# A change to a kernel

A Trainium2 kernel in raw Bass. Each change is traced through the code before it is run; then its result is given, and at the end why.

## The inputs

From the reference program:

~~~python
kernel_name = 'mk_xattn_ffn_d2_seqx_r8_9a0997'
~~~

The reference program's inputs, by name, type and shape:

~~~text
x: float32 [8, 256, 128]
ctx_1024: float32 [8, 256, 128]
L0_xattn_wq: float32 [128, 128]
L0_xattn_bq: float32 [128]
L0_xattn_wk: float32 [128, 128]
L0_xattn_bk: float32 [128]
L0_xattn_wv: float32 [128, 128]
L0_xattn_bv: float32 [128]
L0_xattn_wo: float32 [128, 128]
L0_xattn_bo: float32 [128]
L0_ffn_w1: float32 [512, 128]
L0_ffn_conv_w: float32 [512, 1, 3]
L0_ffn_conv_b: float32 [512]
L0_ffn_w2: float32 [128, 512]
L1_xattn_Wq: float32 [128, 1024]
L1_xattn_bq: float32 [1024]
L1_xattn_Wk: float32 [128, 1024]
L1_xattn_bk: float32 [1024]
L1_xattn_Wv: float32 [128, 1024]
L1_xattn_bv: float32 [1024]
L1_xattn_Wo: float32 [1024, 128]
L1_xattn_bo: float32 [128]
L1_ffn_gate_kernel: float32 [128, 16]
L1_ffn_gate_bias: float32 [16]
L1_ffn_w_gate: float32 [16, 128, 64]
L1_ffn_w_up: float32 [16, 128, 64]
L1_ffn_w_down: float32 [16, 64, 128]
L1_ffn_sw_gate: float32 [128, 128]
L1_ffn_sw_up: float32 [128, 128]
L1_ffn_sw_down: float32 [128, 128]
~~~

## The kernel

This version passes the check below. Parts that the changes do not touch are left out, as marked.

~~~python
from contextlib import ExitStack
import numpy as np
import concourse.bass as bass
from concourse import mybir
F32 = mybir.dt.float32
BF16 = mybir.dt.bfloat16
ALU = mybir.AluOpType
ACT = mybir.ActivationFunctionType
AX = mybir.AxisListType
P = 128
B, S = 8, 256
T = S // P
H0, D0 = 16, 8
WIN = 64
NB = S // WIN
KEYS = 2 * WIN
QT = 32
KT = WIN + QT
HG = 4
PARTS = 3
COMBOS = [(0, 0), (0, 1), (1, 0), (0, 2), (2, 0), (1, 1)]
ROWS = len(COMBOS) * D0
# ... lines 23 to 28 stand in the diff
RING = 3
AHEAD = 5
TOPK, GROUPS, TOPG, GSCALE = 4, 4, 2, 2.5
EG = E // GROUPS
LN_EPS, Q_EPS = 1e-5, 1e-5
# ... lines 34 to 38 left out
SCALE1 = float(D1) ** -0.5
INPUTS = ["x", "ctx", "ctxT", "w0", "columns", "bo", "w1", "w2", "Wq", "Wk", "Wv", "Wo", "bo1",
          "gk", "gb", "mg", "mu", "md"]
COUNT = {"x_in": 16, "ctxT_in": 16, "ctx_in": 16, "qk_rows": 16 * 2 * len(COMBOS), "max_rows": 32, "out_st": 16,
         "xres": 1, "xnT_ps": 1, "xnT_sb": 1, "qk_ps": 1, "qk_sb": 4, "split_r": 1, "split_mid": 1, "parts": 1,
         "v_ps": 1, "v_sb": 1, "s_ps": 8, "rowmax": 8, "maxT_ps": 1, "max_hi": 1, "max_lo": 1,
         "st_ps": 8, "probs": 8, "pv_ps": NB, "rden": 2, "o_div": 2, "op_ps": 1, "x1": 1, "x1_kept": 1,
         "q1_max": 1, "q1_clip": 1, "q1_rec": 1, "q1_s": 1, "q1_inv": 1, "q1_big": 2, "q1_int": 1, "q1T_ps": 1, "q1b_ps": 1,
# ... lines 47 to 53 stand in the diff
for _p in ("l1", "l2", "l3", "l4"):
    COUNT.update({_p + "_st": T, _p + "_mv": T, _p + "_ve": 1, _p + "_rs": 1, _p + "_xn": T})
def layers_kernel(nc, a, out):
    ctx = ExitStack()
    with ctx:
        def sb(name, shape, dt=F32):
            return ctx.enter_context(nc.sbuf_tensor(name, shape, dt))
        def ps(name, shape, dt=F32):
            return ctx.enter_context(nc.psum_tensor(name, shape, dt))
        sem = {n: ctx.enter_context(nc.semaphore(n)) for n in COUNT}
        loaded = {n: ctx.enter_context(nc.semaphore("ld_" + n)) for n in ("l0", "queries", "keys", "ffn", "l1", "sums", "moe")}
        s_fill = ctx.enter_context(nc.semaphore("s_fill"))
        s_const = ctx.enter_context(nc.semaphore("s_const"))
        s_setv = ctx.enter_context(nc.semaphore("s_setv"))
        s_setp = ctx.enter_context(nc.semaphore("s_setp"))
# ... lines 69 to 75 stand in the diff
                if b >= 0:
                    eng.wait_ge(sem[name], b * n + (n if k is None else k + 1))
            else:
                eng.wait_ge(sem[name], b * n + (n if k is None else k + 1))
        w0 = sb("w0_s", [P, 4, P])
        wq, wk, wv, wo = (w0[:, i, :] for i in range(4))
        columns = sb("columns_s", [P, 3 + 4 * HC + 3 * C1])
# ... lines 83 to 87 left out
        bo, bo1 = sb("bo_s", [P, P]), sb("bo1_s", [P, P])
        w1, w2 = sb("w1_s", [P, HC * P]), sb("w2_s", [P, HC * P])
        w1q, w2q = sb("w1q", [P, HC * P], BF16), sb("w2q", [P, HC * P], BF16)
# ... lines 91 to 102 stand in the diff
        mask_s = sb("mask_s", [P, T, KT], BF16)
        mask_t = sb("mask_t", [P, 2, WIN], BF16)
        denom = sb("denom", [P, HG, HG * D0])
        pick = sb("pick", [96, EC, 2, M1], BF16)
        mhalf, eps = sb("mhalf", [P, T]), sb("eps", [P, T])
# ... lines 108 to 110 left out
        ctxT = sb("ctxT_s", [P, WIN + S])
        ctx_all = sb("ctx_all", [P, B, S])
        xn = {p: sb(p + "_xn_s", [P, T, P]) for p in ("l1", "l2", "l3", "l4")}
# ... lines 114 to 117 left out
        xnT = sb("xnT", [P, S])
        qk = sb("qk", [P, 2, S])
        rem = sb("rem", [P, 2, S])
        parts = sb("parts_s", [P, PARTS, 2, S], BF16)
        Q = sb("Q", [ROWS + 2, H0, S], BF16)
        K = sb("K", [ROWS + 2, H0, WIN + S], BF16)
        V = sb("V", [P, NB, H0 // HG, HG, HG * D0])
# ... lines 125 to 129 left out
        x1, x1k = sb("x1_s", [P, T, P]), sb("x1k_s", [P, T, P])
# ... lines 131 to 140 left out
        int2 = sb("int2", [P, HC, S], BF16)
        x2 = sb("x2_s", [P, T, P])
        x2res = sb("x2res_s", [P, T, P])
# ... lines 144 to 150 stand in the diff
        x4T = sb("x4T", [P, S])
        lth = sb("lth", [P, T, E])
# ... lines 153 to 160 left out
        cparts = sb("cparts", [P, T, PARTS, 32], BF16)
# ... lines 162 to 167 left out
        A = [ps(f"A{i}", [P, 512]) for i in range(2)]
        O = ps("O", [P, 2, S])
        F = [ps(f"F{i}", [P, 512]) for i in range(2)]
        MB = [ps(f"M{i}", [P, 512]) for i in range(3)]
        R = [MB[0], MB[1], F[0]]
        CB = [MB[2][:, :], O[:, :, :].rearrange("p a s -> p (a s)")]
        Y = F[1]
# ... lines 175 to 180 stand in the diff
        MOE_LOADS = [(gk, "gk"), (mg, "mg"), (mu, "mu"), (md, "md")]
        N_L0 = 16 * 3
        N_FFN = 16 * len(FFN_LOADS)
# ... lines 184 to 191 stand in the diff
                eng.dma_start(t_[tuple([slice(None)] * len(t_.shape))], a[n]).then_inc(loaded[group], 16)
        def wait_made(eng, sem_, steps, name):
            eng.wait_ge(sem_, len(steps) - steps[::-1].index(name))
# ... lines 195 to 203 stand in the diff
                have(sp, "xres", b - 1)
                have(sp, "l1_xn", b - 1)
                sp.dma_start(x_s[:, :, :], a["x"][b].rearrange("(t p) d -> p t d", p=P)).then_inc(sem["x_in"], 16)
            def load_ctxT(b):
                have(sp, "v_ps", b - 1)
                sp.dma_start(ctxT[:, WIN:], a["ctxT"][b]).then_inc(sem["ctxT_in"], 16)
            def load_ctx(b):
                have(sp, "g_ps", b - 1)
                sp.dma_start(ctxn[:, :, :], a["ctx"][b].rearrange("(t p) d -> p t d", p=P)).then_inc(sem["ctx_in"], 16)
            def spread_parts(b):
# ... lines 214 to 228 stand in the diff
                    sp.dma_start(Q[ROWS + part:ROWS + part + 1, :, :], nhl[:, part, :]).then_inc(sem["max_rows"], 16)
            def store(b):
# ... lines 231 to 246 stand in the diff
                if nxt2:
                    load_x(t + 2)
                    load_ctxT(t + 2)
                if nxt:
                    load_ctx(t + 1)
                if nxt:
# ... lines 253 to 272 stand in the diff
                iteration(t)
            iteration(B - 2, nxt2=False)
            iteration(B - 1, nxt=False, nxt2=False)
# ... lines 276 to 278 left out
        def _(pool):
            done = [0]
            def step(ins):
                assert done[0] < len(CONSTS)
                done[0] += 1
                ins.then_inc(s_const, 1)
                pool.wait_ge(s_const, done[0])
            def make_idents():
                for m_, name in ((ident, "ident"), (identb, "identb")):
                    wait_made(pool, s_fill, FILLS, name)
                    step(pool.affine_select(out=m_[:, :], in_=m_[:, :], compare_op=ALU.not_equal, fill=1.0, base=0,
                                            pattern=[[-1, P]], channel_multiplier=1))
            def make_masks():
                wait_made(pool, s_fill, FILLS, "mask_s")
# ... lines 293 to 309 left out
            def make_pick():
                wait_made(pool, s_fill, FILLS, "pick")
                for k in range(PARTS):
                    m_ = pick[32 * k:32 * k + 32, :, :, :]
                    step(pool.affine_select(out=m_, in_=m_, compare_op=ALU.is_equal, fill=0.0, base=0,
                                            pattern=[[-2, EC], [-1, 2], [0, M1]], channel_multiplier=1))
                assert done[0] == len(CONSTS), done[0]
            def norm(p, b):
                have(pool, p + "_mv", b)
                pool.tensor_tensor(lve[p][:, :], lmv[p][:, :, 1], eps[:, :], ALU.add).then_inc(sem[p + "_ve"], 1)
                have(pool, p + "_ve", b)
                have(pool, p + "_xn", b - 1)
                pool.tensor_tensor(lrs[p][:, :], lve[p][:, :], mhalf[:, :], ALU.pow).then_inc(sem[p + "_rs"], 1)
            def residual(b):
                have(pool, "x_in", b)
                have(pool, "x1", b - 1)
                pool.tensor_tensor(xres[:, :, :], x_s[:, :, :], bo[:, None, :].broadcast_to([P, T, P]), ALU.add)\
                    .then_inc(sem["xres"], 1)
            def split_rem(b):
                have(pool, "qk_sb", b)
                pool.tensor_tensor(rem[:, :, :], qk[:, :, :], parts[:, 0, :, :], ALU.subtract).then_inc(sem["split_r"], 1)
            def split_low(b):
                have(pool, "split_mid", b)
                pool.tensor_tensor(parts[:, 2, :, :], rem[:, :, :], parts[:, 1, :, :], ALU.subtract)\
                    .then_inc(sem["parts"], 1)
# ... lines 335 to 345 left out
            def iteration(t, stage1=True, stage2=True, nxt=True, nxt2=True):
# ... lines 347 to 355 left out
                if nxt:
                    residual(t + 1)
                if stage2:
# ... lines 359 to 374 stand in the diff
                iteration(t)
            iteration(B - 2, nxt2=False)
            iteration(B - 1, nxt=False, nxt2=False)
            iteration(B, stage1=False, nxt=False, nxt2=False)
        @block.scalar
        def _(act):
# ... lines 381 to 387 stand in the diff
                for high in (True, False):
                    for i, (bias, scale) in enumerate(((bqs[:, :], SCALE0), (bk, 1.0))):
                        nc.scalar.activation(parts[:, 0, i, :] if high else qk[:, i, :],
                                             proj_bank(b)[:, S * i:S * i + S],
                                             ACT.Identity, bias=bias, scale=scale).then_inc(sem["qk_sb"], 1)
            def split_mid(b):
                have(act, "split_r", b)
                nc.scalar.activation(parts[:, 1, :, :], rem[:, :, :], ACT.Copy).then_inc(sem["split_mid"], 1)
            def spread_mid(b, i):
                have(act, "split_mid", b)
                have(act, "st_ps", b - 1)
                c = len(COMBOS) - 1
                dst = Q[D0 * c:D0 * c + D0, :, :] if i == 0 else K[D0 * c:D0 * c + D0, :, WIN:]
                act.dma_start(dst, parts[:, 1, i, :]).then_inc(sem["qk_rows"], 16)
            def exps(b, first, last):
                for k in range(first, last):
                    n = k // 2
                    have(act, "st_ps", b, k)
                    have(act, "pv_ps", b, n - 2) if n >= 2 else have(act, "pv_ps", b - 1, n + 2)
                    nc.scalar.activation(PT[:, n % 2, 8 * (k % 2):8 * (k % 2) + 8, :].rearrange("p h q -> p (h q)"),
                                         A[k % 2][:, :], ACT.Exp).then_inc(sem["probs"], 1)
# ... lines 409 to 435 left out
            def gram(b):
                have(act, "g_ps", b)
                have(act, "p_ps", b - 1)
                nc.scalar.activation(G[:, :], F[0][:, 0:P], ACT.Copy).then_inc(sem["g_sb"], 1)
            def gram_values(b, k):
                have(act, "p_ps", b, k)
                have(act, "m_ps", b - 1)
                nc.scalar.activation(PG[:, 4 * k:4 * k + 4, :].rearrange("p h j -> p (h j)"), F[1 - k % 2][:, :],
                                     ACT.Copy).then_inc(sem["p_sb"], 1)
# ... lines 445 to 452 left out
            def logits(b):
                have(act, "lg_ps", b)
                have(act, "gate", b - 1)
                nc.scalar.activation(lth[:, :, :].rearrange("p t e -> p (t e)"), MB[1][:, 0:T * E], ACT.Tanh,
                                     scale=0.5).then_inc(sem["lg_th"], 1)
# ... lines 458 to 467 left out
            def moe(b):
# ... lines 469 to 472 left out
                nc.scalar.activation(cT[:, :], MB[2][0:96, 0:P].bitcast(BF16), ACT.Copy).then_inc(sem["cT_sb"], 1)
                weights(b, 0)
                weights(b, 1)
                for c in range(AHEAD, MC):
# ... lines 477 to 494 stand in the diff
                if nxt:
                    front(t + 1)
# ... lines 497 to 534 left out
                    experts(t - 1, 1)
                if stage2:
# ... lines 537 to 550 stand in the diff
            iteration(B - 1, nxt=False)
            iteration(B, stage1=False, nxt=False)
        @block.tensor
        def _(pe):
            def front(b):
# ... lines 556 to 562 stand in the diff
                have(pe, "probs", b - 1)
                for n in range(NB):
# ... lines 565 to 567 left out
            def qk_proj(b):
                have(pe, "xnT_sb", b)
                bank = proj_bank(b)
                pe.matmul(bank[:, 0:S], wq, xnT[:, :], start=True, stop=True)
                pe.matmul(bank[:, S:2 * S], wk, ctxT[:, WIN:], start=True, stop=True).then_inc(sem["qk_ps"], 1)
            def row_scores(b, first, last):
                if first == 0:
                    have(pe, "qk_rows", b)
                for k in range(first, last):
                    t, hg = k // 4, k % 4
                    bank = A[(k + 1) % 2]
# ... lines 579 to 594 left out
            def max_rows(b):
                have(pe, "rowmax", b)
                pe.transpose(A[1][0:H0 * T, 0:P], mx[:, :, :].rearrange("p h t -> p (h t)"), ident[:, :])\
                    .then_inc(sem["maxT_ps"], 1)
# ... lines 599 to 613 left out
                last.then_inc(sem["st_ps"], 1)
# ... lines 615 to 632 left out
            def out_proj(b):
                have(pe, "o_div", b)
                for t in range(T):
                    last = pe.matmul(O[:, 0, P * t:P * t + P], oT[:, P * t:P * t + P], wo, start=True, stop=True)
                last.then_inc(sem["op_ps"], 1)
# ... lines 638 to 681 left out
            def gram(b):
# ... lines 683 to 687 left out
                last.then_inc(sem["g_ps"], 1)
            def gram_values(b, k):
# ... lines 690 to 694 left out
                pe.matmul(F[1 - k % 2][:, :], G[:, :], BV[:, 4 * k:4 * k + 4, :], start=True, stop=True)\
                    .then_inc(sem["p_ps"], 1)
            def mix(b, first, last):
                if first == 0:
                    have(pe, "p_sb", b)
                    have(pe, "m_b", b - 1)
# ... lines 701 to 709 stand in the diff
                have(pe, "qk_sb", b + 2) if not isinstance(b, int) or b < B - 2 else None
                for t in range(T):
# ... lines 712 to 730 left out
            def gate_up(b, c):
# ... lines 732 to 737 left out
                bank = R[c % RING]
# ... lines 739 to 803 left out
            def setup_bo():
                pe.matmul(O[:, 0, 0:P], bv.broadcast_to([P, P]), wo, start=True, stop=True).then_inc(s_bias, 1)
            def setup_products(first, last):
                pe.wait_ge(loaded["keys"], 16) if first == 0 else pe.wait_ge(loaded["l1"], N_L1)
# ... lines 808 to 814 stand in the diff
                        c = 4 * (k % 2) + i
                        for odd in range(2):
                            p0 = D1 * odd
                            last = pe.matmul(pair[odd][:, P * i:P * i + P], lhs[p0:p0 + D1, c, :], rhs[p0:p0 + D1, c, :],
                                             start=True, stop=True, skip_group_check=True)
                    last.then_inc(s_setp, 1)
# ... lines 821 to 845 stand in the diff
                    mix(t - 1, 0, 2)
# ... lines 847 to 854 stand in the diff
                if stage1:
                    for k in range(2):
# ... lines 857 to 876 left out
                if stage1:
                    values(t, 2)
                    values(t, 3, 0, 1)
                if stage2:
# ... lines 881 to 888 stand in the diff
                    turn3(t - 1)
                if nxt:
# ... lines 891 to 902 left out
                if stage2:
                    logits(t - 1)
                    gate_up(t - 1, 0)
# ... lines 906 to 931 stand in the diff
            iteration(B - 1, nxt=False)
            iteration(B, stage1=False, nxt=False)
        @block.vector
        def _(dve):
            v = nc.vector
            setv = [0]
            def step(ins):
                setv[0] += 1
                ins.then_inc(s_setv, 1)
            def norm_stats(p, src, b, after=None):
                for t in range(T):
                    if after:
                        have(dve, after, b, t)
                    v.bn_stats(lst[p][:, t, :], src[:, t, :]).then_inc(sem[p + "_st"], 1)
# ... lines 946 to 948 left out
            def norm_apply(p, src, b):
                have(dve, p + "_rs", b)
                for t in range(T):
                    v.tensor_scalar(xn[p][:, t, :], src[:, t, :], lmv[p][:, t, 0:1], lrs[p][:, t:t + 1],
                                    ALU.subtract, ALU.mult).then_inc(sem[p + "_xn"], 1)
            def front(b):
                have(dve, "x_in", b)
                norm_stats("l1", x_s, b)
            def front_apply(b):
                have(dve, "xnT_ps", b - 1)
                norm_apply("l1", x_s, b)
            def values_in(b):
                have(dve, "v_ps", b)
                have(dve, "pv_ps", b - 1)
                src = A[0][:, :].rearrange("p (w h d) -> p w h d", h=HG, d=D0)
                dst = V[:, :, :, :, :].rearrange("p n g h c -> p (n g) (h c)")
# ... lines 965 to 989 left out
            def add1(b):
                have(dve, "op_ps", b)
                have(dve, "xres", b)
                have(dve, "x1_kept", b - 1)
                v.tensor_tensor(x1[:, :, :], O[:, 0, :].rearrange("p (t d) -> p t d", t=T), xres[:, :, :], ALU.add)\
                    .then_inc(sem["x1"], 1)
            def ffn_norm(b):
                have(dve, "x1", b)
                norm_stats("l2", x1, b)
            def ffn_max(b):
                have(dve, "l2_xn", b)
                v.tensor_reduce(am1[:, :], xn["l2"][:, :, :], AX.X, ALU.max, apply_absolute_value=True)\
                    .then_inc(sem["q1_max"], 1)
# ... lines 1003 to 1014 left out
                    v.tensor_scalar(big1[:, t, :], xn["l2"][:, t, :], s1[:, t:t + 1], MAGIC, ALU.mult, ALU.add)\
# ... lines 1016 to 1041 left out
            def ffn_quant2(b):
# ... lines 1043 to 1054 left out
                v.tensor_scalar(s2[:, :], rc2[:, :], 127.0, None, ALU.mult).then_inc(sem["q2_s"], 1)
# ... lines 1056 to 1067 left out
            def add2(b):
                have(dve, "f_ps", b)
                have(dve, "q2_inv", b)
                have(dve, "x1_kept", b)
                have(dve, "x2res", b - 1)
# ... lines 1073 to 1081 stand in the diff
                v.tensor_copy(M[:, :], MB[0][:, 0:P]).then_inc(sem["m_sb"], 1)
            def norm3(b):
                norm_stats("l3", x2, b, "x2")
            def attend(b):
                have(dve, "a_ps", b)
                have(dve, "x2res", b)
                for t in range(T):
                    v.tensor_tensor(x3[:, t, :], MB[2][:, P * t:P * t + P], x2res[:, t, :], ALU.add).then_inc(sem["x3"], 1)
                norm_stats("l4", x3, b, "x3")
            def route(b, rows, quant):
# ... lines 1092 to 1124 left out
                for t in range(T):
                    ins = v.tensor_tensor(emask[:, t, 0:E].rearrange("p (g e) -> p g e", g=GROUPS),
# ... lines 1127 to 1155 left out
            def gate(b, c):
# ... lines 1157 to 1159 left out
                v.scalar_tensor_tensor(out=ga[:, c % RING, :], in0=gth[:, c % RING, :], scalar=1.0,
                                       in1=R[c % RING][:, 0:S], op0=ALU.add, op1=ALU.mult).then_inc(sem["m_a"], 1)
            def gate_by_up(b, c):
# ... lines 1163 to 1166 left out
                else:
                    v.scalar_tensor_tensor(out=inter[:, c, :], in0=ga[:, c % RING, :], scalar=0.5,
                                           in1=R[c % RING][:, S:2 * S], op0=ALU.mult, op1=ALU.mult).then_inc(sem["m_b"], 1)
# ... lines 1170 to 1175 left out
            def put(name, ap, value):
                made.append(name)
                v.memset(ap, value).then_inc(s_fill, 1)
            def fill_first():
                put("mhalf", mhalf[:, :], -0.5)
                put("eps", eps[:, :], LN_EPS)
# ... lines 1182 to 1201 stand in the diff
                v.tensor_tensor(bo[:, :], bo[:, :], O[:, 0, 0:P], ALU.add).then_inc(s_bias, 1)
            def setup_queries():
                dve.wait_ge(loaded["queries"], 16)
                step(v.tensor_reduce(qsum[:, :], Wq[:, :, :], AX.X, ALU.add))
                dve.wait_ge(s_setv, 1)
                step(v.tensor_tensor(qshift[:, :], bq1, qsum[:, :], ALU.subtract))
                dve.wait_ge(s_setv, 2)
                step(v.tensor_scalar(qsum[:, :], qshift[:, :], 1.0 / P, None, ALU.mult))
                dve.wait_ge(s_setv, 3)
# ... lines 1211 to 1213 left out
            def setup_magnitudes():
                dve.wait_ge(loaded["ffn"], N_FFN)
                for i, w_ in enumerate((w1, w2)):
# ... lines 1217 to 1224 stand in the diff
                dve.wait_ge(s_setv, setv[0])
            def setup_weights():
                for i, w_ in enumerate((w1, w2)):
                    step(v.tensor_scalar(w_[:, :], w_[:, :], wrec[:, i:i + 1], MAGIC, ALU.mult, ALU.add))
                dve.wait_ge(s_setv, setv[0])
                for w_ in (w1, w2):
                    step(v.tensor_scalar(w_[:, :], w_[:, :], MAGIC, 1.0, ALU.subtract, ALU.min))
                dve.wait_ge(s_setv, setv[0])
                for w_, q_ in ((w1, w1q), (w2, w2q)):
                    step(v.tensor_scalar(q_[:, :], w_[:, :], -1.0, None, ALU.max))
                step(v.memset(hs[:, :, 0:1], 0.0))
# ... lines 1236 to 1283 stand in the diff
                if stage1:
                    attn_out(t, 0)
# ... lines 1286 to 1304 left out
                if stage2:
# ... lines 1306 to 1312 left out
                    for c in range(AHEAD, MC):
                        gate(t - 1, c)
                        if nxt:
                            row_max(t + 1, c - 1)
# ... lines 1317 to 1352 stand in the diff
            iteration(B - 2, nxt2=False)
            iteration(B - 1, nxt=False, nxt2=False)
# ... lines 1355 to 1392 left out
~~~

## The check

Each version is built for the chip and then run in the instruction-level simulator with its race detector on. The run must end, and the outputs must be finite and agree with the reference within bounds. A version can fail by a data race, a semaphore race, a deadlock, NaN or inf, wrong values, a read of memory that it has not written, or a refusal by the build. The simulator fills memory that was never written with NaN and refuses most reads of bytes that still belong to an earlier tile.

## Change 1, to the kernel above

~~~diff
--- before.py
+++ after.py
@@ -23,6 +23,7 @@
 HC = 4
 H1, D1 = 16, 64
 C1 = H1 * D1 // P
+BSTEP = P + 2 * B
 E, M1 = 16, 64
 EC = E * M1 // P
 MC = EC + 1
@@ -47,7 +48,7 @@
          "q1T_sb": 1, "q1b_sb": 1, "h_ps": 2, "h_sb": 2, "c_mid": HC, "c_left": HC, "c_all": HC, "th": 2, "silu": 2,
          "hT_ps": 2, "q2_max": 2, "q2_clip": 1, "q2_rec": 1, "q2_s": 1, "q2_inv": 1, "q2b_ps": 1, "q2b_sb": 1,
          "q2_big": T, "q2_int": T, "f_ps": T, "x2": T, "x2res": 1,
-         "g_ps": 1, "g_sb": 1, "p_ps": 4, "p_sb": 4, "u_slot": 1, "m_ps": 1, "m_sb": 1,
+         "g_ps": 1, "g_sb": 1, "p_ps": 4, "p_sb": 4, "m_ps": 1, "m_sb": 1,
          "x3T_ps": 1, "x3T_sb": 1, "a_ps": 1, "x3": T, "x4T_ps": 1, "x4T_sb": 1,
          "lg_ps": 1, "lg_th": 1, "gate": 21, "cT_ps": 1, "cT_sb": 1,
          "gu_ps": MC, "cb_ps": EC // 2, "cb_sb": EC // 2, "g_th": MC, "m_a": MC, "m_b": MC, "m_c": EC, "y_ps": 1, "out_sb": 1}
@@ -69,7 +70,8 @@
         s_seta = ctx.enter_context(nc.semaphore("s_seta"))
         s_gate2 = ctx.enter_context(nc.semaphore("s_gate2"))
         s_bias = ctx.enter_context(nc.semaphore("s_bias"))
-        s_rows = ctx.enter_context(nc.semaphore("s_rows"))
+        s_fix = ctx.enter_context(nc.semaphore("s_fix"))
+        s_fixr = ctx.enter_context(nc.semaphore("s_fixr"))
         def have(eng, name, b, k=None):
             n = COUNT[name]
             if isinstance(b, int):
@@ -91,12 +93,13 @@
         wabs, wmean, wrec = sb("wabs", [P, 2]), sb("wmean", [P, 2]), sb("wrec", [P, 2])
         Wq, Wk, Wv, Wo = (sb(n, [P, C1, P]) for n in ("Wq_s", "Wk_s", "Wv_s", "Wo_s"))
         qsum, qshift = sb("qsum", [P, C1]), sb("qshift", [P, C1])
-        bkd, bvd = sb("bkd", [P, C1, H1]), sb("bvd", [P, C1, H1])
+        bkd, bvd = sb("bkd", [P, C1 * BSTEP]), sb("bvd", [P, C1 * BSTEP])
         AT, BV = sb("AT", [P, H1, P]), sb("BV", [P, H1, P])
-        csum = sb("csum", [P, B])
-        uflat, pflat = sb("uflat", [B, H1 * P]), sb("pflat", [B, H1 * P])
-        urow, prow = sb("urow", [H1, B, P]), sb("prow", [H1, B, P])
-        arow, brow, brow_n = sb("arow", [H1, P]), sb("brow", [H1, P]), sb("brow_n", [H1, P])
+        csum = sb("csum", [P, (2 * H1 - 1) * B])
+        own = sb("own", [P, B])
+        usum, psum, psum_b = sb("usum", [P, P]), sb("psum", [P, P]), sb("psum_b", [P, P])
+        arow, brow, brow_n = sb("arow", [P, P]), sb("brow", [P, P]), sb("brow_n", [P, P])
+        bown, pown = sb("bown", [P, B, P]), sb("pown", [P, B, P])
         gk, gb, gbh = sb("gk_s", [P, E]), sb("gb_s", [P, E]), sb("gbh", [P, E])
         mg, mu, md = (sb(n, [P, MC, P]) for n in ("mg_s", "mu_s", "md_s"))
         ident, identb, ones = sb("ident", [P, P]), sb("identb", [P, P], BF16), sb("ones", [P, P])
@@ -144,7 +147,6 @@
         ctxn = sb("ctxn", [P, T, P])
         G = sb("G", [P, P])
         PG = sb("PG", [P, H1, P])
-        uslot = sb("uslot", [H1, P])
         M = sb("M", [P, P])
         x3T = sb("x3T", [P, S])
         x3 = sb("x3_s", [P, T, P])
@@ -175,6 +177,10 @@
         OV = [O[:, 0, :], MB[2][:, 0:S]]
         def proj_bank(b):
             return A[1] if isinstance(b, int) and b == 0 else MB[1]
+        def front_bank(b):
+            return F[1] if isinstance(b, int) and b == 0 else MB[1]
+        def product_banks(k):
+            return (MB[0], MB[2]) if k % 2 == 0 else F
         block = ctx.enter_context(nc.Block())
         FFN_LOADS = [(w1, "w1"), (w2, "w2")]
         L1_LOADS = [(Wv, "Wv"), (Wo, "Wo")]
@@ -184,8 +190,8 @@
         N_L1 = 16 * len(L1_LOADS)
         N_SUMS = 16 * 2
         N_MOE = 16 * (len(MOE_LOADS) + 1)
-        FILLS = ["mhalf", "eps", "pad", "ident", "identb", "K_empty", "mask_s", "mask_t", "K", "V", "denom", "ones",
-                 "pick", "cparts"] + ["denom_own"] * HG
+        FILLS = ["mhalf", "eps", "pad", "ident", "identb", "mask_s", "mask_t", "K", "K_empty", "denom", "ones",
+                 "cparts"] + ["denom_own"] * HG + ["V", "pick"]
         CONSTS = ["ident", "identb"] + ["mask_s"] * 10 + ["mask_t"] * 3 + ["pick"] * PARTS
         def load(eng, group, tensors):
             for t_, n in tensors:
@@ -195,9 +201,8 @@
         SV_WQ = 3 + C1
         SV_ABS = SV_WQ + 2
         SV_SCALES = SV_ABS + 2
-        SV_BD = SV_SCALES + 12 + 7
-        SV_ROWS = SV_BD + 3
-        SV_END = SV_ROWS + 9
+        SV_BD = SV_SCALES + 12 + 9
+        SA_AT, SA_BV = 1 + 4, 1 + 8
         @block.sync
         def _(sp):
             def load_x(b):
@@ -214,15 +219,18 @@
                 have(sp, "st_ps", b - 1)
                 for part, made in enumerate(("qk_sb", "split_mid", "parts")):
                     have(sp, made, b, 0)
-                    for c, (pq, _) in enumerate(COMBOS[:-1]):
-                        if pq == part:
-                            sp.dma_start(Q[D0 * c:D0 * c + D0, :, :], parts[:, pq, 0, :]).then_inc(sem["qk_rows"], 16)
+                    queries(b, part)
                     if part == 0:
                         have(sp, "qk_sb", b, 1)
-                    for c, (_, pk) in enumerate(COMBOS[:-1]):
-                        if pk == part:
-                            sp.dma_start(K[D0 * c:D0 * c + D0, :, WIN:], parts[:, pk, 1, :])\
-                                .then_inc(sem["qk_rows"], 16)
+                    keys(b, part)
+            def queries(b, part):
+                for c, (pq, _) in enumerate(COMBOS[:-1]):
+                    if pq == part:
+                        sp.dma_start(Q[D0 * c:D0 * c + D0, :, :], parts[:, pq, 0, :]).then_inc(sem["qk_rows"], 16)
+            def keys(b, part):
+                for c, (_, pk) in enumerate(COMBOS[:-1]):
+                    if pk == part:
+                        sp.dma_start(K[D0 * c:D0 * c + D0, :, WIN:], parts[:, pk, 1, :]).then_inc(sem["qk_rows"], 16)
             def spread_max(b):
                 have(sp, "max_lo", b)
                 for part in range(2):
@@ -231,16 +239,12 @@
                 have(sp, "out_sb", b)
                 sp.dma_start(out[b].rearrange("(t p) d -> p t d", p=P), y[:, :, :]).then_inc(sem["out_st"], 16)
             load_x(0)
-            load(sp, "l0", [(w0, "w0"), (columns, "columns")])
-            sp.dma_start(bo[:, :], a["bo"].partition_broadcast(P)).then_inc(loaded["l0"], 16)
+            load(sp, "l0", [(w0, "w0")])
             wait_made(sp, s_fill, FILLS, "pad")
             load_ctxT(0)
+            load(sp, "l0", [(columns, "columns")])
+            sp.dma_start(bo[:, :], a["bo"].partition_broadcast(P)).then_inc(loaded["l0"], 16)
             wait_made(sp, s_fill, FILLS, "K")
-            def regroup():
-                sp.wait_ge(s_setv, SV_ROWS + 8)
-                for src, dst in ((uflat, urow), (pflat, prow)):
-                    for b_ in range(B):
-                        sp.dma_start(dst[:, b_, :], src[b_:b_ + 1, :]).then_inc(s_rows, 16)
             def iteration(t, nxt=True, nxt2=True, stage2=True):
                 if nxt:
                     spread_parts(t + 1)
@@ -253,20 +257,34 @@
                     spread_max(t + 1)
                 if stage2:
                     store(t - 1)
-            spread_parts(0)
+            have(sp, "qk_sb", 0, 0)
+            queries(0, 0)
+            load_ctxT(1)
+            have(sp, "split_mid", 0)
+            queries(0, 1)
+            keys(0, 1)
+            load_x(1)
+            have(sp, "parts", 0)
+            queries(0, 2)
+            keys(0, 2)
+            load_ctx(0)
             sp.dma_start(bo1[:, :], a["bo1"].partition_broadcast(P)).then_inc(loaded["sums"], 16)
             sp.dma_start(ctx_all[:, :, :], a["ctxT"].rearrange("b p s -> p b s")).then_inc(loaded["sums"], 16)
-            load_x(1)
-            load_ctxT(1)
-            load_ctx(0)
             spread_max(0)
-            spread_parts(1)
+            load(sp, "moe", MOE_LOADS)
+            sp.dma_start(gb[:, :], a["gb"].partition_broadcast(P)).then_inc(loaded["moe"], 16)
+            have(sp, "st_ps", 0)
+            have(sp, "qk_sb", 1, 0)
+            queries(1, 0)
+            have(sp, "split_mid", 1)
+            queries(1, 1)
+            keys(1, 1)
+            have(sp, "parts", 1)
+            queries(1, 2)
+            keys(1, 2)
             load_x(2)
             load_ctxT(2)
             load_ctx(1)
-            load(sp, "moe", MOE_LOADS)
-            sp.dma_start(gb[:, :], a["gb"].partition_broadcast(P)).then_inc(loaded["moe"], 16)
-            regroup()
             spread_max(1)
             iteration(1)
             with sp.Fori(2, B - 2) as t:
@@ -359,16 +377,30 @@
                     weigh(t - 1)
                 if nxt2:
                     norm("l1", t + 2)
+            def own_rows():
+                pool.wait_ge(s_fix, 5)
+                pool.tensor_tensor(psum_b[:, :], psum[:, :], brow_n[:, :], ALU.add).then_inc(s_fixr, 1)
+                pool.wait_ge(s_setv, SV_BD)
+                which = own[:, :, None].broadcast_to([P, B, P])
+                pool.tensor_tensor(bown[:, :, :], brow[:, None, :].broadcast_to([P, B, P]), which, ALU.mult).then_inc(s_fixr, 1)
+                pool.wait_ge(s_fixr, 1)
+                pool.tensor_tensor(pown[:, :, :], psum_b[:, None, :].broadcast_to([P, B, P]), which, ALU.mult)\
+                    .then_inc(s_fixr, 1)
             make_idents()
             norm("l1", 0)
             make_masks()
             split_rem(0)
-            split_low(0)
-            make_pick()
             pool.wait_ge(s_bias, 2)
             residual(0)
+            split_low(0)
             norm("l1", 1)
-            iteration(0, stage2=False)
+            make_pick()
+            split_rem(1)
+            split_low(1)
+            norm("l2", 0)
+            residual(1)
+            norm("l1", 2)
+            own_rows()
             pool.wait_ge(loaded["sums"], N_SUMS)
             iteration(1)
             with pool.Fori(2, B - 2) as t:
@@ -381,7 +413,11 @@
             def front(b):
                 have(act, "xnT_ps", b)
                 have(act, "qk_ps", b - 1)
-                nc.scalar.activation(xnT[:, :], proj_bank(b)[:, 0:S], ACT.Copy).then_inc(sem["xnT_sb"], 1)
+                nc.scalar.activation(xnT[:, :], front_bank(b)[:, 0:S], ACT.Copy).then_inc(sem["xnT_sb"], 1)
+            def spread_keys(b, first, last):
+                for c in range(first, last):
+                    if COMBOS[c][1] == 0:
+                        act.dma_start(K[D0 * c:D0 * c + D0, :, WIN:], parts[:, 0, 1, :]).then_inc(sem["qk_rows"], 16)
             def proj(b):
                 have(act, "qk_ps", b)
                 have(act, "qk_rows", b - 1)
@@ -477,18 +513,28 @@
                     experts(b, c)
                     if c in (AHEAD, AHEAD + 2):
                         weights(b, (c - AHEAD) // 2 + 2)
+            nc.scalar.preload_act_table_set("exp_and_others")
             load(act, "queries", [(Wq, "Wq")])
             load(act, "keys", [(Wk, "Wk")])
             act.wait_ge(loaded["l0"], N_L0)
             nc.scalar.activation(bqs[:, :], bq, ACT.Copy, scale=SCALE0).then_inc(s_seta, 1)
             act.wait_ge(s_seta, 1)
-            def setup():
-                for k in range(8):
+            def setup(first, last):
+                for k in range(2 * first, 2 * last):
                     r, odd = k // 2, k % 2
-                    act.wait_ge(s_setp, (1, 2, 4, 5)[r])
+                    act.wait_ge(s_setp, r + 1)
                     dst = (AT if r < 2 else BV)[:, 8 * (r % 2) + odd:8 * (r % 2) + 8:2, :]
-                    nc.scalar.activation(dst, (MB if r % 2 == 0 else F)[odd][:, :].rearrange("p (h j) -> p h j", j=P), ACT.Copy, scale=SCALE1 if k < 4 else 1.0)\
-                        .then_inc(s_seta, 1)
+                    nc.scalar.activation(dst, product_banks(r)[odd][:, :].rearrange("p (h j) -> p h j", j=P), ACT.Copy,
+                                         scale=SCALE1 if k < 4 else 1.0).then_inc(s_seta, 1)
+            def bias_rows():
+                act.wait_ge(s_setp, 6)
+                nc.scalar.activation(arow[:, :], MB[1][:, 0:P], ACT.Copy, scale=SCALE1).then_inc(s_fix, 1)
+                nc.scalar.activation(brow[:, :], MB[1][:, P:2 * P], ACT.Copy).then_inc(s_fix, 1)
+                nc.scalar.activation(brow_n[:, :], MB[1][:, P:2 * P], ACT.Copy, scale=float(S)).then_inc(s_fix, 1)
+            def sum_rows():
+                act.wait_ge(s_setp, 7)
+                nc.scalar.activation(usum[:, :], MB[0][:, 0:P], ACT.Copy).then_inc(s_fix, 1)
+                nc.scalar.activation(psum[:, :], MB[0][:, P:2 * P], ACT.Copy).then_inc(s_fix, 1)
             def iteration(t, stage1=True, stage2=True, nxt=True):
                 if stage2:
                     ffn_in(t - 1)
@@ -537,14 +583,31 @@
                     moe(t - 1)
             front(0)
             proj(0)
-            load(act, "ffn", FFN_LOADS)
-            load(act, "l1", L1_LOADS)
+            wait_made(act, s_fill, FILLS, "K")
+            have(act, "qk_sb", 0, 1)
+            spread_keys(0, 0, 3)
             split_mid(0)
-            wait_made(act, s_fill, FILLS, "K")
+            spread_keys(0, 3, ROWS // D0)
             spread_mid(0, 0)
             spread_mid(0, 1)
-            setup()
-            iteration(0, stage2=False)
+            load(act, "l1", L1_LOADS)
+            load(act, "ffn", FFN_LOADS)
+            setup(0, 2)
+            front(1)
+            setup(2, 3)
+            proj(1)
+            setup(3, 4)
+            split_mid(1)
+            exps(0, 0, 2 * NB)
+            have(act, "qk_sb", 1, 1)
+            spread_keys(1, 0, ROWS // D0)
+            spread_mid(1, 0)
+            spread_mid(1, 1)
+            gram(0)
+            for k in range(4):
+                gram_values(0, k)
+            bias_rows()
+            sum_rows()
             iteration(1)
             with act.Fori(2, B - 1) as t:
                 iteration(t)
@@ -556,7 +619,7 @@
                 have(pe, "l1_xn", b)
                 have(pe, "q1b_sb", b - 2)
                 for t in range(T):
-                    last = pe.transpose(proj_bank(b)[:, P * t:P * t + P], xn["l1"][:, t, :], ident[:, :])
+                    last = pe.transpose(front_bank(b)[:, P * t:P * t + P], xn["l1"][:, t, :], ident[:, :])
                 last.then_inc(sem["xnT_ps"], 1)
             def values_proj(b):
                 have(pe, "ctxT_in", b)
@@ -701,9 +764,10 @@
                 for h in range(first, last):
                     pe.matmul(MB[0][:, 0:P], AT[:, h, :], PG[:, h, :], start=(h == 0), stop=False)
                 if last == H1:
-                    have(pe, "u_slot", b)
-                    pe.matmul(MB[0][:, 0:P], uslot[:, :], brow[:, :], start=False, stop=False)
-                    pe.matmul(MB[0][:, 0:P], arow[:, :], prow[:, b, :], start=False, stop=True).then_inc(sem["m_ps"], 1)
+                    if isinstance(b, int) and b == 0:
+                        pe.wait_ge(s_fixr, 3)
+                    pe.matmul(MB[0][:, 0:P], usum[:, :], bown[:, b, :], start=False, stop=False)
+                    pe.matmul(MB[0][:, 0:P], arow[:, :], pown[:, b, :], start=False, stop=True).then_inc(sem["m_ps"], 1)
             def turn3(b):
                 have(pe, "l3_xn", b)
                 have(pe, "q1b_sb", b)
@@ -808,7 +872,7 @@
                 pe.wait_ge(s_setv, SV_WQ)
                 for k in range(first, last):
                     lhs, rhs = (Wk, Wq) if k < 2 else (Wv, Wo)
-                    pair = MB if k % 2 == 0 else F
+                    pair = product_banks(k)
                     if k >= 2:
                         pe.wait_ge(s_seta, 2 * k - 1)
                     for i in range(4):
@@ -821,25 +885,22 @@
             def setup_scales():
                 pe.wait_ge(s_setv, SV_ABS)
                 wait_made(pe, s_fill, FILLS, "denom_own")
-                pe.matmul(MB[2][:, 0:2], ones[:, :], wabs[:, :], start=True, stop=True).then_inc(s_setp, 1)
+                have(pe, "qk_sb", 1)
+                pe.matmul(MB[1][:, 0:2], ones[:, :], wabs[:, :], start=True, stop=True).then_inc(s_setp, 1)
             def setup_bias_rows():
-                pe.wait_ge(s_seta, 9)
                 pe.wait_ge(s_setv, SV_BD)
                 for i, (d_, w_) in enumerate(((bkd, Wq), (bvd, Wo))):
                     for c in range(C1):
-                        last = pe.matmul(MB[1][0:H1, P * i:P * i + P], d_[:, c, :], w_[:, c, :], start=(c == 0),
+                        last = pe.matmul(MB[1][:, P * i:P * i + P], d_[:, P * c:P * c + P], w_[:, c, :], start=(c == 0),
                                          stop=(c == C1 - 1))
                 last.then_inc(s_setp, 1)
             def setup_sum_rows():
-                pe.wait_ge(s_setv, SV_ROWS)
-                for k in range(8):
-                    src = AT if k < 4 else BV
-                    bank = MB[k % 2]
-                    if k >= 2:
-                        pe.wait_ge(s_setv, SV_ROWS + k - 1)
-                    pe.matmul(bank[0:B, :], csum[:, :], src[:, 4 * (k % 4):4 * (k % 4) + 4, :], start=True, stop=True)\
-                        .then_inc(s_setp, 1)
-                pe.wait_ge(s_setv, SV_ROWS + 8)
+                for i, w_ in enumerate((AT, BV)):
+                    for h in range(H1):
+                        at = B * (H1 - 1 - h)
+                        last = pe.matmul(MB[0][:, P * i:P * i + P], csum[:, at:at + P], w_[:, h, :], start=(h == 0),
+                                         stop=(h == H1 - 1))
+                last.then_inc(s_setp, 1)
             def iteration(t, stage1=True, stage2=True, nxt=True):
                 if stage2:
                     ffn_in(t - 1)
@@ -847,8 +908,6 @@
                     ffn_up(t - 1)
                     mix(t - 1, 2, 5)
                 if nxt:
-                    if not stage2:
-                        pe.wait_ge(s_setv, SV_ROWS)
                     front(t + 1)
                 if stage2:
                     mix(t - 1, 5, 8)
@@ -881,8 +940,6 @@
                     ffn_down(t - 1)
                 if stage1:
                     values(t, 3, 1, 2)
-                    if not stage2:
-                        pe.wait_ge(s_seta, 9)
                     gram(t)
                 if stage2:
                     mix(t - 1, 12, H1)
@@ -906,26 +963,50 @@
                     gate_up(t - 1, 1)
                 if stage2:
                     experts(t - 1, t + 1 if nxt else None)
-                elif nxt:
-                    wait_made(pe, s_const, CONSTS, "pick")
-                    setup_sum_rows()
-                    row_scores(t + 1, 0, 8)
-                    max_rows(t + 1)
+            def first_iteration():
+                for k in range(4):
+                    key_scores(0, k)
+                pe.wait_ge(s_bias, 2)
+                pe.wait_ge(s_seta, SA_BV)
+                values(0, 0)
+                key_scores(0, 4)
+                key_scores(0, 5)
+                values(0, 1)
+                key_scores(0, 6)
+                key_scores(0, 7)
+                values(0, 2)
+                values(0, 3)
+                gram(0)
+                values_proj(1)
+                out_proj(0)
+                for k in range(4):
+                    gram_values(0, k)
+                pe.wait_ge(s_setv, SV_SCALES)
+                setup_bias_rows()
+                setup_sum_rows()
+                row_scores(1, 0, 8)
+                max_rows(1)
+                wait_made(pe, s_const, CONSTS, "pick")
+                pe.wait_ge(s_fix, 5)
             wait_made(pe, s_const, CONSTS, "identb")
             front(0)
             pe.wait_ge(loaded["l0"], N_L0)
+            have(pe, "ctxT_in", 0)
+            pe.matmul(proj_bank(0)[:, S:2 * S], wk, ctxT[:, WIN:], start=True, stop=True)
+            have(pe, "xnT_sb", 0)
+            pe.matmul(proj_bank(0)[:, 0:S], wq, xnT[:, :], start=True, stop=True).then_inc(sem["qk_ps"], 1)
             values_proj(0)
-            qk_proj(0)
             setup_bo()
             setup_products(0, 2)
             wait_made(pe, s_const, CONSTS, "mask_t")
             row_scores(0, 0, 8)
             max_rows(0)
+            front(1)
+            setup_products(2, 3)
+            qk_proj(1)
+            setup_products(3, 4)
             setup_scales()
-            setup_products(2, 4)
-            setup_bias_rows()
-            pe.wait_ge(s_setv, SV_SCALES)
-            iteration(0, stage2=False)
+            first_iteration()
             iteration(1)
             with pe.Fori(2, B - 1) as t:
                 iteration(t)
@@ -1073,9 +1154,6 @@
                 for t in range(T):
                     v.scalar_tensor_tensor(out=x2[:, t, :], in0=F[1][:, P * t:P * t + P], scalar=iv2[:, t:t + 1],
                                            in1=x1k[:, t, :], op0=ALU.mult, op1=ALU.add).then_inc(sem["x2"], 1)
-            def mix_in(b):
-                have(dve, "m_ps", b - 1)
-                v.tensor_copy(uslot[:, :], urow[:, b, :]).then_inc(sem["u_slot"], 1)
             def mix_out(b):
                 have(dve, "m_ps", b)
                 have(dve, "a_ps", b - 1)
@@ -1182,20 +1260,20 @@
                 put("pad", ctxT[:, 0:WIN], 0.0)
                 put("ident", ident[:, :], 0.0)
                 put("identb", identb[:, :], 0.0)
-            def fill_masks():
-                put("K_empty", K[:, :, 0:WIN], 0.0)
                 put("mask_s", mask_s[:, :, :], 0.0)
                 put("mask_t", mask_t[:, :, :], 0.0)
-            def fill_rest():
                 put("K", K[32:ROWS + 2, :, WIN:], 1.0)
-                put("V", V[:, :, :, :, :], 0.0)
+            def fill_small():
+                put("K_empty", K[:, :, 0:WIN], 0.0)
                 put("denom", denom[:, :, :], 0.0)
                 put("ones", ones[:, :], 1.0)
-                put("pick", pick[:, :, :, :], 1.0)
                 put("cparts", cparts[:, :, :, :], 0.0)
                 wait_made(dve, s_fill, FILLS, "cparts")
                 for h in range(HG):
                     put("denom_own", denom[:, h, D0 * h:D0 * h + D0], 1.0)
+            def fill_rest():
+                put("V", V[:, :, :, :, :], 0.0)
+                put("pick", pick[:, :, :, :], 1.0)
                 assert made == FILLS
             def setup_bo():
                 dve.wait_ge(s_bias, 1)
@@ -1217,8 +1295,8 @@
                     step(v.tensor_reduce(wabs[:, i:i + 1], w_[:, :], AX.X, ALU.add, apply_absolute_value=True))
                 assert setv[0] == SV_ABS
             def setup_scales():
-                dve.wait_ge(s_setp, 3)
-                step(v.tensor_scalar(wmean[:, :], MB[2][:, 0:2], 1.0 / (HC * P * P), Q_EPS, ALU.mult, ALU.max))
+                dve.wait_ge(s_setp, 5)
+                step(v.tensor_scalar(wmean[:, :], MB[1][:, 0:2], 1.0 / (HC * P * P), Q_EPS, ALU.mult, ALU.max))
                 dve.wait_ge(s_setv, setv[0])
                 step(v.reciprocal(wrec[:, :], wmean[:, :]))
                 assert setv[0] == SV_SCALES
@@ -1236,48 +1314,32 @@
                 step(v.memset(hs[:, :, S + 1:S + 2], 0.0))
                 for r_ in (gsum, emask, repg, repe):
                     step(v.memset(r_[:, :, :], GONE))
-                step(v.memset(bkd[:, :, :], 0.0))
-                step(v.memset(bvd[:, :, :], 0.0))
+                step(v.memset(bkd[:, :], 0.0))
+                step(v.memset(bvd[:, :], 0.0))
+                step(v.memset(csum[:, :], 0.0))
                 dve.wait_ge(s_setv, setv[0])
                 for d_, b_ in ((bkd, bk1), (bvd, bv1)):
-                    flat = d_[:, :, :].rearrange("p c h -> p (c h)")
+                    blocks = d_[:, :].rearrange("p (c x) -> p c x", x=BSTEP)
                     for half in range(2):
                         rows = slice(D1 * half, D1 * half + D1)
-                        step(v.tensor_copy(flat[rows, half:half + (H1 + 2) * (C1 - 1) + 1:H1 + 2], b_[rows, :]))
+                        step(v.tensor_copy(blocks[rows, :, B * half:B * half + B],
+                                           b_[rows, :, None].broadcast_to([D1, C1, B])))
                 dve.wait_ge(loaded["sums"], N_SUMS)
-                step(v.tensor_reduce(csum[:, :], ctx_all[:, :, :], AX.X, ALU.add))
-                assert setv[0] == SV_BD
-            def setup_bias_rows():
-                dve.wait_ge(s_setp, 6)
-                step(v.tensor_scalar(arow[:, :], MB[1][0:H1, 0:P], SCALE1, None, ALU.mult))
-                step(v.tensor_copy(brow[:, :], MB[1][0:H1, P:2 * P]))
-                step(v.tensor_scalar(brow_n[:, :], MB[1][0:H1, P:2 * P], float(S), None, ALU.mult))
-                assert setv[0] == SV_ROWS, setv[0]
-            def setup_sum_rows():
-                for k in range(8):
-                    dve.wait_ge(s_setp, 7 + k)
-                    step(v.tensor_copy((uflat if k < 4 else pflat)[:, 4 * P * (k % 4):4 * P * (k % 4) + 4 * P],
-                                       MB[k % 2][0:B, :]))
-            def setup_rows():
-                dve.wait_ge(s_rows, 16 * 2 * B)
-                dve.wait_ge(s_setv, setv[0])
-                step(v.tensor_tensor(prow[:, :, :], prow[:, :, :], brow_n[:, None, :].broadcast_to([H1, B, P]), ALU.add))
-                dve.wait_ge(s_setv, setv[0])
-                assert setv[0] == SV_END
+                step(v.tensor_reduce(csum[:, B * (H1 - 1):B * H1], ctx_all[:, :, :], AX.X, ALU.add))
+                step(v.tensor_reduce(own[:, :], ident[:, :].rearrange("p (h b) -> p b h", b=B), AX.X, ALU.add))
+                assert setv[0] == SV_BD, setv[0]
             def iteration(t, stage1=True, stage2=True, nxt=True, nxt2=True, second=False):
                 if nxt:
                     front_apply(t + 1)
                 if stage2:
                     ffn_take(t - 1)
                 if second:
-                    setup_rows()
                     dve.wait_ge(loaded["moe"], N_MOE)
                     step(v.tensor_scalar(gbh[:, :], gb[:, :], 0.5, None, ALU.add))
                     dve.wait_ge(s_setv, setv[0])
                 if stage2:
                     ffn_conv(t - 1, 0)
                     ffn_conv(t - 1, 1)
-                    mix_in(t - 1)
                     ffn_silu(t - 1, 0)
                     ffn_silu(t - 1, 1)
                     ffn_quant2(t - 1)
@@ -1317,36 +1379,48 @@
                         gate_by_up(t - 1, c)
                         if stage1 and c == AHEAD:
                             ffn_quant(t)
-                else:
-                    ffn_max(t)
-                    ffn_quant(t)
-                    setup_sum_rows()
-                    for k in range(8):
-                        row_max(t + 1, k)
                 if nxt:
                     max_parts(t + 1)
                 if nxt2:
                     front(t + 2)
                 if stage2:
                     finish(t - 1)
+            def first_iteration():
+                attn_out(0, 0)
+                attn_out(0, 1)
+                values_in(1)
+                add1(0)
+                ffn_norm(0)
+                row_max(1, 0)
+                row_max(1, 1)
+                norm_apply("l2", x1, 0)
+                ffn_max(0)
+                ffn_quant(0)
+                for k in range(2, 8):
+                    row_max(1, k)
+                max_parts(1)
+                front(2)
             fill_first()
             front(0)
-            fill_masks()
+            fill_small()
             front_apply(0)
-            fill_rest()
             dve.wait_ge(loaded["l0"], N_L0)
             setup_queries()
+            setup_bo()
+            fill_rest()
+            wait_made(dve, s_fill, FILLS, "V")
             values_in(0)
-            setup_bo()
-            setup_magnitudes()
-            for k in range(8):
+            front(1)
+            for k in range(4):
+                row_max(0, k)
+            front_apply(1)
+            for k in range(4, 8):
                 row_max(0, k)
             max_parts(0)
+            setup_magnitudes()
             setup_scales()
             setup_weights()
-            setup_bias_rows()
-            front(1)
-            iteration(0, stage2=False)
+            first_iteration()
             iteration(1, second=True)
             with dve.Fori(2, B - 2) as t:
                 iteration(t)
~~~

### Trace

1. The hunks, in order.
   - `BSTEP` = 128 + 16 = 144. `u_slot` goes. `s_rows` becomes `s_fix` and `s_fixr`.
   - `bkd`/`bvd` become [P, 1152] and `csum` [P, 248]. `own`, `usum`, `psum`, `psum_b`, `bown`, `pown` are new, and `uslot`, `urow`, `prow`, `uflat`, `pflat` go.
   - `front_bank` (F[1] for b=0, else MB[1]) and `product_banks` are new. FILLS is reordered and the `SV_*` constants change.
   - SP: `queries` and `keys` split out, new preamble order, `regroup` gone.
   - Pool: `own_rows`, first iteration unrolled.
   - ACT: `spread_keys`, `setup(first, last)`, `bias_rows`, `sum_rows`, a table preload.
   - PE: key projection first for b=0, `front(1)` and `qk_proj(1)` moved before `first_iteration`, setup rows rewritten.
   - DVE: fills regrouped, `mix_in` gone, first iteration unrolled.

2. Does the padded arithmetic select the right rows? For `csum`, at = 8(15-h) runs 120..0, and at+128 ≤ 248. Data sits in columns 120..127, so window column m = 8h..8h+7. Row 8h+b of `usum` is therefore batch b against AT[h]. For `bkd`, block c starts at 144c, which is 16c inside window 128c. Adding 8*half gives 8(2c+half), the rows of head 2c+half. Block c+1 lands at 16c+144, outside; block c-1 ends below 0. `own[p,b]` sums ident[p, 8h+b] over h, which is 1 exactly when p%8 == b. `bown` and `pown` then keep one row per head, so both products in `mix` equal the old rank-16 sums. `brow_n` keeps the factor S.

3. Do the counts agree? SV_WQ=11, SV_ABS=13, SV_SCALES=15. `setup_weights` steps 6+2+4 = 12, then 3 memsets + 4 copies + 2 reductions = 9, so SV_BD = 36. `s_setp`: products 1..4, scales 5, bias rows 6, sum rows 7; the readers wait 5, 6 and 7. `s_seta`: 1, then 5 after setup(0,2), 9 at the end = SA_BV. `s_fix` reaches 5 and `s_fixr` 3. All match.

4. `qk_rows` needs 12 DMAs (192) per batch. SP sends queries 3+1+1 and keys 1+1 = 7. ACT sends c=0, 2, 4 = 3, plus 2 from `spread_mid`. The sum is 12 for b=0, and 12 for b=1.

5. FILLS now has K before K_empty, so a wait for "K" no longer covers K_empty. Who orders it before `row_scores(0)`? DVE runs `fill_small` before `front_apply(0)`, PE waits `l1_xn`, and the DVE queue is strict FIFO. PE also waits SV_WQ. Put order equals the FILLS list, and "V" is awaited before `values_in(0)`.

6. PSUM banks. `front(0)` uses F[1]; PE waits `xnT_sb` 0 before product k=1 writes F. Product k=2 writes MB[0] and MB[2] after s_seta ≥ 3, while MB[1] holds xnT of b=1. Product k=3 writes F after s_seta ≥ 5. `setup_scales` writes MB[1] after `have(pe, "qk_sb", 1)`. Bias rows write MB[1] after SV_BD, past the DVE read. Sum rows write MB[0] after s_seta 9. PE waits `s_fix` 5 before `iteration(1)` reuses MB[0] and MB[1]. These hold.

7. Is there a cycle? `max_parts(0)` follows `front_apply(1)`, which needs Pool `norm("l1", 1)`, DVE `front(1)` and `x_in` 1. SP issues `load_x(1)` after `split_mid` 0 and waits `xres` 0. Pool gives `xres` 0 after s_bias 2, which DVE gives after `setup_queries`. None of these waits on max_parts. ACT setup(2,3), proj(1), setup(3,4) match PE products(2,3), qk_proj(1), products(3,4). `own_rows` waits only for ACT results produced before `iteration(1)`. No cycle appears.

8. Are reused SBUF buffers guarded? `parts`: `proj(1)` waits all 192 of `qk_rows` 0. K for b=1: SP waits `st_ps` 0, and ACT has passed `exps(0, 0, 8)`. `xnT`: `front(1)` waits `qk_ps` 0. ctxT for b=1 is written after `v_ps` 0, and both b=0 reads precede `values_proj(0)`'s increment on PE. Space falls: roughly 27 KiB per partition removed, 21 KiB added.

9. Who makes the new ctxT visible to its readers? For b=0, the added `have(pe, "ctxT_in", 0)` stands in front of the key matmul. For b=1 the PE order is `front(1)`, `setup_products(2, 3)`, `qk_proj(1)`. `qk_proj` has one wait, `have(pe, "xnT_sb", b)`, then reads `ctxT[:, WIN:]`. The printed wait for `ctxT_in` is in `values_proj(b)`, and `values_proj(1)` now comes in `first_iteration`, after `gram(0)`. `front` waits `l1_xn` and `q1b_sb`; `setup_products` waits `loaded`, `s_setv`, `s_seta`; `max_rows` waits `rowmax`.

10. Could another path carry it? `xnT_sb` 1 leads back to `xnT_ps` 1, `l1_xn` 1, and `x_in` = 32. SP issues `load_ctxT(1)` before `load_x(1)`, so the only link is two DMAs on one queue. The Trainium skill, in DMA: Bandwidth & Descriptors, states that completion is not FIFO per issuing engine, and that only the full semaphore count says all data landed. No printed instruction before `qk_proj(1)` waits for `ctxT_in` ≥ 32, so the DMA write of ctxT and the PE read stay unordered.

11. Did the old path have that wait? The old `iteration(0)` placed `qk_proj(1)` in lines left out, so this cannot be read off. `turn3(t - 1)` waits `qk_sb` of t+1, so the loop's projection comes before it. Part of `row_scores` is also left out. The unrolled preamble shows no replacement for b=1, though it does for b=0.

12. Weighing: arithmetic, counts, banks and slot reuse hold. The exposed access is the key projection of batch 1 reading ctxT against `load_ctxT(1)`. The data probably lands early, so values would likely be right and the race detector would be what objects. A detector that trusts one queue's order, or a wait in the unprinted lines, would let it pass. The forecast is a data race on ctxT.

Verdict before the run: it fails with a data race (chance of passing: 42 in 100).

### Result

The version passed the check. It also gave the right result on a Trainium2 chip.

## Why change 1 passed

A near version failed with a data race:

~~~text
PsumBankConflict: PSUM bank conflict (core 0): Activation READ(A1) and the earlier PE WRITE(A1) both use PSUM bank 1, partitions 0-31, and nothing orders them: the earlier instruction is PE instruction #3 and engine Activation is only synchronized with PE instructions through #2.
Prior Instruction I-1330 :  PE Matmult wait:S[ctxT_in]>=16 out=[dt.float32@A1_set+256:[[512, 128], [1, 256]]] in=[dt.float32@ctxT_s_set+64:[[320, 128], [1, 256]], dt.float32@w0_s_set+128:[[512, 128], [1, 128]]] start_tensor_calc=True stop_tensor_calc=True tile_size=(128, 128) tile_position=(0, 0) 
[cut]
~~~

From that version to this one:

~~~diff
--- before.py
+++ after.py
@@ -178,4 +178,6 @@
         def proj_bank(b):
             return A[1] if isinstance(b, int) and b == 0 else MB[1]
+        def front_bank(b):
+            return F[1] if isinstance(b, int) and b == 0 else MB[1]
         def product_banks(k):
             return (MB[0], MB[2]) if k % 2 == 0 else F
@@ -412,5 +414,5 @@
                 have(act, "xnT_ps", b)
                 have(act, "qk_ps", b - 1)
-                nc.scalar.activation(xnT[:, :], proj_bank(b)[:, 0:S], ACT.Copy).then_inc(sem["xnT_sb"], 1)
+                nc.scalar.activation(xnT[:, :], front_bank(b)[:, 0:S], ACT.Copy).then_inc(sem["xnT_sb"], 1)
             def spread_keys(b, first, last):
                 for c in range(first, last):
@@ -618,5 +620,5 @@
                 have(pe, "q1b_sb", b - 2)
                 for t in range(T):
-                    last = pe.transpose(proj_bank(b)[:, P * t:P * t + P], xn["l1"][:, t, :], ident[:, :])
+                    last = pe.transpose(front_bank(b)[:, P * t:P * t + P], xn["l1"][:, t, :], ident[:, :])
                 last.then_inc(sem["xnT_ps"], 1)
             def values_proj(b):
~~~

The most exposed change is the start of batch 0 on PE. The key product, `pe.matmul(proj_bank(0)[:, S:2 * S], wk, ctxT[:, WIN:], ...)`, now comes before `have(pe, "xnT_sb", 0)`. It writes A[1] columns 256..511 while ACT may still be copying xnT out of PSUM. `front_bank` keeps this right: for b=0 both the transposes and ACT's copy use F[1], so the two engines touch different banks.

In the near version both used `proj_bank(b)`, so A[1]. The message names exactly that pair. PE #3 writes `A1_set+256` after `ctxT_in` and before the wait for `xnT_sb`. ACT is synchronized through #2, the last of two transposes. Disjoint columns do not help: the PSUM page forbids two engines in one bank and quadrant at once.

F[1] is next written by product k=1, after PE has passed `xnT_sb` 0. For b=1 `front_bank` and `proj_bank` are both MB[1], but `qk_proj` waits for `xnT_sb` first. The old order had that wait before either projection.

The read of batch 1's ctxT has no printed `ctxT_in` wait. It raised no report, and the chip result was right. Likely the checker orders DMAs of one queue, or a left-out part of `row_scores` supplies an order; neither is shown.

The trace in hindsight. The forecast was wrong. Steps 9 and 10 turned the missing `ctxT_in` wait before `qk_proj(1)` into a reported race. The facts stand: `qk_proj` waits only for `xnT_sb`, and the DMA page denies FIFO completion. What was assumed is that the checker applies that page to two DMAs of the SP queue. `load_ctxT(1)` is followed on that queue by `queries(0, 1)`, `keys(0, 1)` and `load_x(1)`. PE is ordered after these through the full `qk_rows` count of 192 and through `x_in` at 32. Step 10 saw only the `x_in` link. One correct chip run does not prove the order in general.

Step 6 listed F[1] for `front(0)` and its next writer, but never set the early key matmul on A[1] beside ACT's xnT copy. That was the real bank risk, and `front_bank(b)` in both `front` functions closes it. The counts of steps 2 to 4 and the space estimate of step 8 recount correctly. Step 7 is wrong that `own_rows` waits only for ACT results: it also has `pool.wait_ge(s_setv, SV_BD)`, a count that DVE reaches in `setup_weights` before its `first_iteration`, so the finding of no cycle is unchanged.

To carry over. When a matmul is moved ahead of a wait on another engine's PSUM read, compare banks rather than columns and follow the bank helper on both engines. Keep a DMA hazard found from the skill page separate from a forecast that the checker will report it.
